# A change to a kernel

A Trainium2 kernel in raw Bass. Each change is traced through the code before it is run; then its result is given, and at the end why.

## The inputs

From the reference program:

~~~python
kernel_name = 'mk_seq_postln_d1_jaxref_r4_65d54b'
~~~

The reference program's inputs, by name, type and shape:

~~~text
L0_attn_x: float32 [8, 512, 256]
L0_attn_w_qkv: float32 [768, 256]
L0_attn_w_ky: float32 [256, 256]
L0_attn_w_proj: float32 [256, 256]
L0_ffn_w1_w: float32 [1024, 256]
L0_ffn_w1_s: float32 [1024]
L0_ffn_w2_w: float32 [1024, 256]
L0_ffn_w2_s: float32 [1024]
L0_ffn_h1_w: float32 [1024, 1024]
L0_ffn_h1_s: float32 [1024]
L0_ffn_h2_w: float32 [1024, 1024]
L0_ffn_h2_s: float32 [1024]
L0_ffn_w3_w: float32 [256, 1024]
L0_ffn_w3_s: float32 [256]
~~~

## The kernel

This version passes the check below. Parts that the changes do not touch are left out, as marked.

~~~python
import math
from contextlib import ExitStack
import numpy as np
import concourse.bass as bass
from concourse import mybir
F32 = mybir.dt.float32
F32R = mybir.dt.float32r
I32 = mybir.dt.int32
ALU = mybir.AluOpType
ACT = mybir.ActivationFunctionType
AX = mybir.AxisListType
P = 128
BATCH, T, D = 8, 512, 256
H, HD = 16, 16
F = 1024
TI = T // P
DT = D // P
FT = F // P
HU = H // 2
PAIRS = HU // 2
UNITS = 2 * BATCH
COPIES = 4
SW = 32
ONE, EXP = HD, HD + 1
USED = HD + 2
STEPS = PAIRS
# ... lines 27 to 33 left out
for _name, _kt, _cols in (("w1", DT, F), ("w2", DT, F), ("h1", FT, F), ("h2", FT, F), ("w3", FT, D)):
    FF_COLS[_name] = (_at, _kt, _cols)
    _at += _kt * _cols
FF_TOTAL = _at
PIECE = 512
PIECES = FF_TOTAL // PIECE
# ... lines 40 to 46 left out
class Unit:
    def __init__(self, batch, half):
        self.batch, self.half = batch, half
        self.index = 2 * batch + half
    def shift(self, n):
        half = self.half + n
        return Unit(self.batch + half // 2, half % 2)
FIRST_W = STEPS + LAG
FIRST_CHECK = 3
def reach(engine, sem, value):
    if isinstance(value, int) and value <= 0:
        return
    engine.wait_ge(sem, value)
def at_most(value, limit):
    return min(value, limit) if isinstance(value, int) else value
def reach_alone(engine, sem, value, passed):
    reach(engine, sem, value)
    engine.sem_inc(passed, 1)
def attention_phase(nc, a, x1, wf, differ_sum):
    with ExitStack() as ctx:
        def sb(name, shape, dt=F32):
            return ctx.enter_context(nc.sbuf_tensor(name, shape, dt))
        def sem(name):
            return ctx.enter_context(nc.semaphore(name))
        def bank(name):
            return ctx.enter_context(nc.psum_tensor(name, [P, 512], F32))
        y_bank = [bank("y_bank0"), bank("y_bank1")]
        w_bank = [bank("w_bank0"), bank("w_bank1"), bank("w_bank2")]
        acc = bank("acc_bank")
        flip = bank("flip_bank")
        misc = bank("misc_bank")
        w_hi = sb("w_hi", [P, DT, 4, D], F32R)
        w_lo = sb("w_lo", [P, DT, 4, D], F32R)
        wp_hi = sb("wp_hi", [P, DT, D], F32R)
        wp_lo = sb("wp_lo", [P, DT, D], F32R)
        ident = sb("ident", [P, P])
        tri = sb("tri", [P, 2, P])
        count = sb("count", [P, TI])
        sum_exp = sb("sum_exp", [P, SW])
# ... lines 86 to 92 stand in the diff
        k_hi, k_lo = sb("k_hi", [P, T], F32R), sb("k_lo", [P, T], F32R)
        qc_hi, qc_lo = sb("qc_hi", [P, T], F32R), sb("qc_lo", [P, T], F32R)
        q_stack = [sb(f"q_stack{t}", [P, PAIRS, T], F32R) for t in range(2)]
        ky_stack = [sb(f"ky_stack{t}", [P, PAIRS, T], F32R) for t in range(2)]
        k_stack = [sb(f"k_stack{t}", [P, PAIRS, T], F32R) for t in range(2)]
        qc_stack = [sb(f"qc_stack{t}", [P, PAIRS, T], F32R) for t in range(2)]
        v_stage = sb("v_stage", [P, TI, HU, HD])
        v_aug = [sb(f"v_aug{t}", [P, TI, HU, SW]) for t in range(2)]
        RING = 4
        e_ring, w_ring = sb("e_ring", [P, RING, W_COLS]), sb("w_ring", [P, RING, W_COLS])
        e_buf, w_buf = ([ring[:, i, :] for i in range(RING)] for ring in (e_ring, w_ring))
        w_raw = e_ring[:].rearrange("p r c -> p (r c)")[:, 0:DT * 4 * D].rearrange("p (k n c) -> p k n c", k=DT, n=4)
        wp_raw = w_buf[0][:, 0:DT * D].rearrange("p (k c) -> p k c", k=DT)
        acc_copy = sb("acc_copy", [P, T])
        acc_turned = sb("acc_turned", [P, TI, 2, 2, USED])
        agg = [sb(f"agg{t}", [P, TI, HU]) for t in range(2)]
        agg_eps = sb("agg_eps", [P, TI, 2 * HU])
        c_cols = sb("c_cols", [P, TI, 2 * HU])
        c_spread = sb("c_spread", [P, TI, 2, HD, PAIRS])
        att_raw = sb("att_raw", [P, TI, H, HD + 1])
        base = sb("base", [P, TI, H])
        v_sum = sb("v_sum", [P, TI, H, HD])
        base_v = sb("base_v", [P, TI, H, HD])
        att = base_v[:].rearrange("p i h d -> p i (h d)")
        base_sum = sb("base_sum", [P, TI, H])
# ... lines 118 to 124 stand in the diff
        var_eps, rstd, minus_half = sb("var_eps", [P, TI]), sb("rstd", [P, TI]), sb("minus_half", [P, TI])
        acc_zeroed = sem("acc_zeroed")
        made_once = sem("made_once")
        consts_in = sem("consts_in")
        kind_in = [sem(f"kind_in{n}") for n in range(4)]
        weights_hi, weights_lo = sem("weights_hi"), sem("weights_lo")
        xt_in = sem("xt_in")
        xn_in = sem("xn_in")
        xt_split = sem("xt_split")
        xt_hi_made = sem("xt_hi_made")
        k_ready, v_ready = sem("k_ready"), sem("v_ready")
        q_ready, ky_ready = sem("q_ready"), sem("ky_ready")
        k_hi_made, k_lo_made = sem("k_hi_made"), sem("k_lo_made")
        q_hi_made, q_lo_made = sem("q_hi_made"), sem("q_lo_made")
# ... lines 139 to 155 left out
        acc_kept = sem("acc_kept")
        agg_added, att_added = sem("agg_added"), sem("att_added")
        cols_step = sem("cols_step")
        spread_ready = sem("spread_ready")
        qc_made = sem("qc_made")
        qc_hi_made, qc_lo_made = sem("qc_hi_made"), sem("qc_lo_made")
        base_made = sem("base_made")
        v_sum_ready, v_sum_copied = sem("v_sum_ready"), sem("v_sum_copied")
        base_step = sem("base_step")
        att_step = sem("att_step")
        turned = sem("turned")
        turned_hi, turned_lo = sem("turned_hi"), sem("turned_lo")
        proj_ready = sem("proj_ready")
        res_made = sem("res_made")
# ... lines 170 to 176 stand in the diff
                          minus_half=minus_half, rstd=rstd)
        rows = [slice(64 * par, 64 * par + 64) for par in range(2)]
        block = ctx.enter_context(nc.Block())
        def tiles_of(c):
# ... lines 181 to 186 stand in the diff
        def run(slot, fori):
# ... lines 188 to 198 stand in the diff
            slot(Unit(BATCH + 1, 0), y=False, project=False, w=NONE, before=(False, False), out=BATCH - 1)
            slot(Unit(BATCH + 1, 1), y=False, project=False, w=NONE, before=(False, False), norm=BATCH - 1)
        def sums_of(s, y, w, before):
            return before if s == 0 else (y, s - 1 in w)
        @block.sync
        def _(sp):
            sp.dma_start(xt_raw[:], a["xt"][0]).then_inc(xt_in, 16)
            for n in range(4):
                sp.dma_start(w_raw[:, :, n, :], a["w4"][:, :, n, :]).then_inc(kind_in[n], 16)
            sp.dma_start(ident[:], a["ident"]).then_inc(consts_in, 16)
            sp.dma_start(wp_raw, a["wp"]).then_inc(consts_in, 16)
            sp.dma_start(tri[:], a["tri"]).then_inc(consts_in, 16)
            sp.dma_start(count[:], a["count"]).then_inc(consts_in, 16)
            def stack(dst, hi, lo, hi_made, lo_made, copies, used, u, sem):
                reach_alone(sp, hi_made, u.index + 1, sp_passed)
                reach(sp, used, 24 * (u.index - 1))
                for half, src in enumerate((hi, lo)):
                    if half == 1:
                        reach(sp, lo_made, u.index + 1)
                    for r in (r for r in range(COPIES) if copies[r] == half):
                        for par in range(2):
                            to = dst[u.half][64 * par + HD * r:64 * par + HD * r + HD, :, :]
                            sp.dma_start(to.bitcast(F32), src[64 * par:64 * par + 64, :].bitcast(F32)).then_inc(sem[u.half], 16)
            LEFT, RIGHT = (0, 0, 1, 1), (0, 1, 0, 1)
            def stack_q(u):
                stack(q_stack, q_hi, q_lo, q_hi_made, q_lo_made, RIGHT, y_scores, u, q_stacked)
            def stack_ky(u):
                stack(ky_stack, ky_hi, ky_lo, ky_hi_made, ky_lo_made, LEFT, y_scores, u, ky_stacked)
            def stack_qc(v):
# ... lines 228 to 270 stand in the diff
                nc.gpsimd.memset(v_aug[t][:, :, :, HD:SW], 0.0)
            nc.gpsimd.memset(minus_half[:], -0.5)
            nc.gpsimd.memset(sum_exp[:], 0.0).then_inc(made_once, 1)
            pool.wait_ge(made_once, 1)
            for t in range(2):
                nc.gpsimd.memset(v_aug[t][:, :, :, ONE:ONE + 1], 1.0)
            nc.gpsimd.memset(sum_exp[:, EXP:EXP + 1], 1.0).then_inc(made_once, 1)
            def mask(buf, done):
                for blocks in (buf[:, 0:1024].rearrange("p (b c) -> p b c", b=2)[:, :, 0:P],
                               buf[:, 896:1152].rearrange("p (b c) -> p b c", b=2)):
                    nc.gpsimd.affine_select(out=blocks, in_=blocks, compare_op=ALU.is_ge, fill=0.0, base=0,
                                            pattern=[[0, 2], [1, P]], channel_multiplier=-1).then_inc(done, 1)
            def mask_e(k, n):
                reach_alone(pool, e_clipped, HU * k.index + n + 1, pool_passed)
                mask(e_buf[n % RING], e_masked)
            def mask_w(u, n):
                reach_alone(pool, ln_done, HU * u.index + n + 1, pool_passed)
                mask(w_buf[n % RING], w_masked)
            def spread_values(u):
                reach(pool, v_staged, u.index + 1)
                reach_alone(pool, acc_done, step_of(u.shift(-2), PAIRS - 1) + 1, pool_passed)
# ... lines 292 to 301 left out
            def keep_sums(k, s, y, w):
                reach(pool, acc_kept, STEPS * k.index + s + 1)
# ... lines 304 to 313 left out
            def slot(k, y=True, w=ALL, before=(True, True), divide=None, norm=None, **_):
                for s in range(STEPS):
                    sums = sums_of(s, y, w, before)
                    summed = (k, s - 1) if s else (k.shift(-1), STEPS - 1)
                    for par in range(2):
                        if y:
                            mask_e(k, 2 * s + par)
                        if par == 0 and sums[1]:
                            u, m = weights_of(*summed)
                            mask_w(u, 2 * m + 1)
                        if par == 1 and s in w:
                            u, m = weights_of(k, s)
                            mask_w(u, 2 * m)
                        if par == 0 and s == 3 and y:
                            spread_values(k)
                        if par == 0 and s == 0 and divide is not None:
                            base_times(divide)
                        if par == 0 and s == 0 and norm is not None:
                            norm_root(nc, pool, norm, norm_tiles)
                    if any(sums):
                        keep_sums(*summed, *sums)
            run(slot, pool.Fori)
        @block.scalar
        def _(act):
            nc.scalar.preload_act_table_set("natural_log_exp_and_others")
            def weights_split(n):
                act.wait_ge(kind_in[n], 16)
                nc.scalar.copy(w_hi[:, :, n, :], w_raw[:, :, n, :]).then_inc(weights_hi, 1)
            def split_x(b):
                reach(act, xt_in, 16 * (b + 1))
                reach(act, v_ready, 2 * b)
                nc.scalar.copy(xt_hi[:], xt_raw[:]).then_inc(xt_hi_made, 1)
            def stack_free(stacked, u):
                reach(act, stacked[u.half], 16 * STACK_DMAS * (u.batch + 1))
            def q_split(u):
# ... lines 349 to 351 left out
                nc.scalar.mul(q_full[u.half][:], misc[:], HD ** -0.5)
                stack_free(q_stacked, u.shift(-1))
                nc.scalar.mul(q_hi[:], misc[:], HD ** -0.5).then_inc(q_hi_made, 1)
            def ky_split(u):
                reach(act, ky_ready, u.index + 1)
                stack_free(ky_stacked, u.shift(-1))
                nc.scalar.copy(ky_hi[:], misc[:]).then_inc(ky_hi_made, 1)
            def k_split(u):
                reach(act, k_ready, u.index + 1)
                stack_free(k_stacked, u.shift(-1))
                nc.scalar.copy(k_hi[:], misc[:]).then_inc(k_hi_made, 1)
            def v_copy(u):
                reach(act, v_ready, u.index + 1)
                reach(act, v_spread, u.index)
                nc.scalar.copy(v_stage[:].rearrange("p i h d -> p (i h d)"), misc[:]).then_inc(v_staged, 1)
            def exps(k, s, par):
                n = 2 * s + par
                reach(act, acc_done, STEPS * k.index + s - 1)
                for c, (at, cols) in enumerate(CHUNK_COLS):
                    reach(act, y_scores, 24 * k.index + 3 * n + c + 1)
                    nc.scalar.activation(e_buf[n % RING][:, at:at + cols], y_bank[(3 * n + c) % 2][:, 0:cols], ACT.Exp).then_inc(exp_done, 1)
# ... lines 373 to 376 left out
            def qc_split(v):
                reach(act, qc_made, v.index + 1)
                stack_free(qc_stacked, v.shift(-1))
                nc.scalar.copy(qc_hi[:], q_full[v.half][:]).then_inc(qc_hi_made, 1)
# ... lines 381 to 386 left out
            def v_sum_copy(v):
# ... lines 388 to 390 left out
                nc.scalar.copy(v_sum[:, :, HU * v.half:HU * v.half + HU, :],
                               misc[:].rearrange("p (i h d) -> p i h d", i=TI, h=HU)).then_inc(v_sum_copied, 1)
            def turn_hi(b, ct):
                reach(act, turned, 2 * b + ct + 1)
                nc.scalar.copy(att_hi[:, ct, :], misc[:]).then_inc(turned_hi, 1)
            def copy_sums(step):
                reach(act, acc_done, step + 1)
                reach(act, acc_flipped, step)
                nc.scalar.copy(acc_copy[:], acc[:]).then_inc(acc_copied, 1)
            def keep_flipped(step, agg_count, att_count):
                reach(act, acc_flipped, step + 1)
                reach(act, agg_added, agg_count)
                reach(act, att_added, att_count)
# ... lines 404 to 414 stand in the diff
                    summed = (k, s - 1) if s else (k.shift(-1), STEPS - 1)
                    if y:
                        exps(k, s, 0)
                    if s == 0 and out is not None:
                        turn_hi(out, 0)
                    if s == 2 and 2 in w:
                        v_sum_copy(k.shift(-1))
                    if sums[1]:
                        logs(*weights_of(*summed), 1)
                    if s == 0 and x is not None:
                        split_x(x)
                    if s == 0 and out is not None:
                        turn_hi(out, 1)
                    if s == 1 and 2 in w:
                        base_make(k.shift(-1))
                        qc_split(k.shift(-1))
                    if y:
                        exps(k, s, 1)
                    if s in w:
# ... lines 434 to 440 stand in the diff
                    if any(sums):
                        keep_flipped(step - 1, at_most(step - 1, UNITS * PAIRS), at_most(step - 1 - FIRST_W, UNITS * PAIRS))
            split_x(0)
            weights_split(0)
            weights_split(1)
            q_split(Unit(0, 0))
            weights_split(2)
            ky_split(Unit(0, 0))
            weights_split(3)
            k_split(Unit(0, 0))
            act.wait_ge(consts_in, 64)
            nc.scalar.copy(wp_hi[:], wp_raw).then_inc(weights_hi, 1)
            v_copy(Unit(0, 0))
            run(slot, act.Fori)
        @block.vector
        def _(dve):
# ... lines 457 to 465 left out
            def lo_of(lo, hi, made, count, then, scale=1.0):
                reach(dve, made, count)
                nc.vector.scalar_tensor_tensor(out=lo, in0=misc[:], scalar=scale, in1=hi.bitcast(F32),
# ... lines 469 to 484 left out
            def absolute(k, s, par):
                u, m = weights_of(k, s)
                n = 2 * m + par
                reach(dve, acc_done, STEPS * k.index + s - 1)
                for c, (at, cols) in enumerate(CHUNK_COLS):
                    reach(dve, w_scores, 24 * u.index + 3 * n + c + 1)
                    nc.vector.tensor_scalar(w_buf[n % RING][:, at:at + cols].bitcast(I32), w_bank[c][:, 0:cols].bitcast(I32),
# ... lines 492 to 507 left out
            def scale_q(v):
                reach(dve, spread_ready, v.index + 1)
                nc.vector.tensor_tensor(q_full[v.half][:], misc[:], q_full[v.half][:], ALU.mult).then_inc(qc_made, 1)
# ... lines 511 to 515 left out
            def normalise(b):
                start = ATT_STEPS * b
                reach(dve, att_added, 2 * PAIRS * (b + 1))
                reach(dve, base_step, 2 * (b + 1))
                reach(dve, turned, 2 * b)
                raw = att_raw[:].rearrange("p i h c -> p (i h) c")
                sums = base_v[:].rearrange("p i h d -> p (i h) d")
                nc.vector.scalar_tensor_tensor(out=att_den[:], in0=raw[:, :, ONE], scalar=EPS,
                                               in1=base_sum[:].rearrange("p i h -> p (i h)"),
                                               op0=ALU.add, op1=ALU.add).then_inc(att_step, 1)
                nc.vector.tensor_tensor(sums, sums, raw[:, :, 0:HD], ALU.add).then_inc(att_step, 1)
                reach(dve, att_step, start + 2)
                nc.vector.reciprocal(att_inv[:], att_den[:]).then_inc(att_step, 1)
                reach(dve, att_step, start + 3)
                nc.vector.tensor_tensor(sums, sums,
# ... lines 531 to 554 stand in the diff
                    if y:
                        clip(k, 2 * s)
                    if s == 0 and out is not None:
                        turn_lo(out, 0)
                    if s == 1 and 2 in w:
                        scale_q(k.shift(-1))
                    if s in w:
                        absolute(k, s, 0)
                    if s == 0 and out is not None:
                        turn_lo(out, 1)
                    if s == 0 and x is not None:
                        split_x(x)
                    if s == 1 and 2 in w:
                        qc_split(k.shift(-1))
                    if s in (2, 3) and out is not None:
                        residual(out, s - 2)
                    if s == 3 and divide is not None:
                        normalise(divide)
                    if y:
                        clip(k, 2 * s + 1)
                    if s in w:
                        absolute(k, s, 1)
                    if s == 1 and norm is not None:
                        norm_apply(nc, dve, norm, norm_tiles)
# ... lines 579 to 585 stand in the diff
            split_x(0)
            weights_split(0)
            weights_split(1)
            q_split(Unit(0, 0))
            weights_split(2)
            ky_split(Unit(0, 0))
            weights_split(3)
            k_split(Unit(0, 0))
            dve.wait_ge(weights_hi, 5)
            nc.vector.tensor_tensor(wp_lo[:], wp_raw, wp_hi[:].bitcast(F32), ALU.subtract).then_inc(weights_lo, 1)
            run(slot, dve.Fori)
        @block.tensor
        def _(pe):
            misc_readers = []
# ... lines 600 to 603 left out
            def three(out, left, right, first, last):
                (lh, ll), (rh, rl) = left, right
                nc.tensor.matmul(out, lh, rh, start=first, stop=False)
                nc.tensor.matmul(out, ll, rh, start=False, stop=False)
                return nc.tensor.matmul(out, lh, rl, start=False, stop=last)
            def project_t(u, kind, done):
                reach(pe, xt_split, u.batch + 1)
                m = slice(P * u.half, P * u.half + P)
                for kt in range(DT):
                    mm = three(misc[:], (w_hi[:, kt, kind, m], w_lo[:, kt, kind, m]),
                               (xt_hi[:, kt, :], xt_lo[:, kt, :]), kt == 0, kt == DT - 1)
# ... lines 615 to 624 left out
            def v_proj(u):
                take_misc((v_staged, u.index + 1))
                m = slice(P * u.half, P * u.half + P)
                for i in range(TI):
                    tok = slice(P * i, P * i + P)
                    for kt in range(DT):
                        mm = three(misc[:, tok], (xt_hi[:, kt, tok], xt_lo[:, kt, tok]),
                                   (w_hi[:, kt, 3, m], w_lo[:, kt, 3, m]), kt == 0, kt == DT - 1)
                mm.then_inc(v_ready, 1)
            def chunk(out, left, right, u, n, c):
                r, p = rows[n % 2], n // 2
                for at, j in tiles_of(c):
                    mm = nc.tensor.matmul(out[:, at:at + T - P * j], left[u.half][r, p, P * j:P * j + P],
# ... lines 638 to 664 left out
            def sum_keys(of, stationary, first, last):
                for turn, _ in enumerate(KEY_TILES[0]):
                    for par in range(2):
                        for g, key_tiles in enumerate(KEY_TILES):
                            j = key_tiles[turn]
                            at = SW * (2 * par + g)
                            mm = nc.tensor.matmul(acc[at:at + SW, P * j:T], stationary(j, par),
                                                  of(par)[:, W_AT[j]:W_AT[j] + T - P * j],
                                                  start=first and turn == 0, stop=last and turn == 1)
                return mm
            def sum_exps(k, s, alone):
                step = STEPS * k.index + s
# ... lines 677 to 681 left out
            def sum_weights(k, s, alone):
                u, m = weights_of(k, s)
                step = STEPS * k.index + s
# ... lines 685 to 695 left out
            def spread_c(v):
                take_misc((qc_made, v.index + 1))
                reach(pe, cols_step, 5 * (v.index + 1))
                for i in range(TI):
                    mm = nc.tensor.transpose(misc[:, P * i:P * i + P],
                                             c_spread[:, i, :, :, :].rearrange("p r d q -> p (r d q)"), ident[:])
                mm.then_inc(spread_ready, 1)
            def sum_values(v):
                take_misc((v_sum_copied, v.index + 1))
                reach(pe, v_spread, v.index + 1)
                out = misc[:].rearrange("p (i h d) -> p i h d", i=TI, h=HU)
                values = v_aug[v.half][:, :, :, 0:HD]
                mm = nc.tensor.matmul(misc[:], tri[:, 0, :], values.rearrange("p i h d -> p (i h) d"), start=True, stop=False)
                for i in range(1, TI):
                    for j in range(i):
                        mm = nc.tensor.matmul(misc[:, P * i:P * i + P], tri[:, 1, :], v_aug[v.half][:, j, :, 0:HD],
                                              start=False, stop=(i == TI - 1 and j == i - 1))
                mm.then_inc(v_sum_ready, 1)
            def turn(b, ct):
                take_misc((turned_lo, 2 * b + ct + 1))
                reach(pe, att_step, ATT_STEPS * (b + 1))
                for i in range(TI):
                    mm = nc.tensor.transpose(misc[:, P * i:P * i + P], att[:, i, P * ct:P * ct + P], ident[:])
                mm.then_inc(turned, 1)
            def project_out(b, half):
                take_misc((res_made, 2 * b + half + 1))
                reach(pe, turned_lo, 2 * (b + 1))
                for i2 in range(2):
                    i = 2 * half + i2
                    tok = slice(P * i, P * i + P)
                    for ct in range(DT):
                        mm = three(misc[:, D * i2:D * i2 + D], (att_hi[:, ct, tok], att_lo[:, ct, tok]),
                                   (wp_hi[:, ct, :], wp_lo[:, ct, :]), ct == 0, ct == DT - 1)
                mm.then_inc(proj_ready, 1)
            def slot(k, y=True, project=True, w=ALL, before=(True, True), out=None, first_in_loop=False, **_):
                if first_in_loop:
                    misc_readers[:] = [(v_staged, k.index + 1)]
                for s in range(STEPS):
                    sums = sums_of(s, y, w, before)
                    summed = (k, s - 1) if s else (k.shift(-1), STEPS - 1)
                    scores(k, s, 0, y, s in w)
                    if s == 0 and out is not None:
                        turn(out, 0)
                    if sums[0]:
                        sum_exps(*summed, not sums[1])
                    if s == 0 and out is not None:
                        turn(out, 1)
                    if s == 1 and 2 in w:
                        spread_c(k.shift(-1))
                    if s in (2, 3) and out is not None:
                        project_out(out, s - 2)
                    scores(k, s, 1, y, s in w)
                    if sums[1]:
                        sum_weights(*summed, not sums[0])
                    if project:
                        (ky_proj, q_proj, k_proj, v_proj)[s](k.shift(1))
                    if any(sums):
                        flip_sums(STEPS * k.index + s - 1)
            for n, proj in enumerate((q_proj, ky_proj, k_proj, v_proj)):
                pe.wait_ge(weights_lo, n + 1)
                proj(Unit(0, 0))
# ... lines 757 to 760 left out
            run(slot, pe.Fori)
def norm_statistics(nc, dve, b, s):
    base = LN_STEPS * b
    for i in range(TI):
        nc.vector.bn_stats(s["stats"][:, i, :], s["res"][:, i, :]).then_inc(s["ln_step"], 1)
    reach_alone(dve, s["ln_step"], base + TI, s["passed"])
# ... lines 767 to 773 left out
def norm_apply(nc, dve, b, s):
    reach(dve, s["root_made"], b + 1)
    for i in range(TI):
        nc.vector.tensor_scalar(s["res"][:, i, :], s["res"][:, i, :], s["mv"][:, i, 0:1], s["rstd"][:, i:i + 1],
                                ALU.subtract, ALU.mult).then_inc(s["ln_step"], 1)
def feed_forward_phase(nc, a, x1, wf, differ_sum, out):
    with ExitStack() as ctx:
        def sb(name, shape, dt=F32):
            return ctx.enter_context(nc.sbuf_tensor("f_" + name, shape, dt))
        def sem(name):
            return ctx.enter_context(nc.semaphore("f_" + name))
# ... lines 785 to 791 left out
        w = {n: w_all[:, at:at + kt * cols].rearrange("p (k m) -> p k m", k=kt) for n, (at, kt, cols) in FF_COLS.items()}
        scales = sb("scales", [P, 4, FT])
        s3 = sb("s3", [P, 2, D])
# ... lines 795 to 797 left out
        x_turn, x_res = sb("x_turn", [P, TI, D]), sb("x_res", [P, TI, D])
# ... lines 799 to 803 left out
        res = sb("res", [P, TI, D])
# ... lines 805 to 813 left out
        LAYER_TILES = 4 * FT
        f_ready = sem("f_ready")
        silu_done, gate_done = sem("silu_done"), sem("gate_done")
        gelu_done = sem("gelu_done")
        h_hi_made, h_split = sem("h_hi_made"), sem("h_split")
        y_ready, y_scaled = sem("y_ready"), sem("y_scaled")
        res_made = sem("res_made")
        ln_step, root_made, minus_half_made = sem("ln_step"), sem("root_made"), sem("minus_half_made")
        stored = sem("stored")
        sp_passed, dve_passed = sem("sp_passed"), sem("dve_passed")
        norm = dict(passed=dve_passed, ln_step=ln_step, root_made=root_made, res=res, stats=stats, mv=mv, var_eps=var_eps,
                          minus_half=minus_half, rstd=rstd)
        block = ctx.enter_context(nc.Block())
        @block.sync
# ... lines 828 to 837 stand in the diff
                if n == "w2":
                    for i in range(2):
                        sp.dma_start(s3[:, i, :], a["s3"].partition_broadcast(P)).then_inc(consts_in, 16)
            def load(c):
                reach_alone(sp, turned, 2 * c + 2, sp_passed)
                sp.dma_start(x_turn[:], x1[(c + 1) % BATCH]).then_inc(turn_in, 16)
                reach_alone(sp, res_made, 2 * c, sp_passed)
                sp.dma_start(x_res[:], x1[c]).then_inc(res_in, 16)
            def store(c):
                reach_alone(sp, ln_step, LN_STEPS * c + LN_STEPS, sp_passed)
                sp.dma_start(out[c].rearrange("(i p) d -> p i d", p=P), res[:]).then_inc(stored, 16)
            load(0)
            with sp.Fori(1, BATCH) as c:
                load(c)
                store(c - 1)
            store(BATCH - 1)
            sp.wait_ge(stored, 16 * BATCH)
        @block.gpsimd
        def _(pool):
            nc.gpsimd.memset(minus_half[:], -0.5).then_inc(minus_half_made, 1)
            pool.wait_ge(minus_half_made, 1)
            with pool.Fori(0, BATCH) as c:
                norm_root(nc, pool, c, norm)
        @block.scalar
        def _(act):
            def turn_hi(c, ct):
                act.wait_ge(turned, 2 * c + ct + 1)
                nc.scalar.copy(xt_hi[:, ct, :], turn_bank[ct][:]).then_inc(turned_hi, 1)
# ... lines 866 to 871 left out
            def gate_hi(c, m):
                act.wait_ge(gate_done, FT * c + m + 1)
                nc.scalar.copy(ha_hi[:, m, :], h_full[m % 2][:]).then_inc(h_hi_made, 1)
# ... lines 875 to 883 left out
            with act.Fori(0, BATCH) as c:
# ... lines 885 to 895 left out
        def _(dve):
            nc.vector.memset(ones[:], 1.0).then_inc(ones_made, 1)
            dve.wait_ge(differ_summed, 1)
            nc.vector.tensor_reduce(ones[0:1, 0:1], out_bank[0][0:1, 0:STEPS], AX.X, ALU.add).then_inc(total_made, 1)
# ... lines 900 to 918 left out
            def output(c, part):
                if part in (1, 2):
                    half = part - 1
                    two = slice(2 * half, 2 * half + 2)
                    reach(dve, stored, 16 * c)
                    dve.wait_ge(y_ready, 2 * c + half + 1)
                    nc.vector.tensor_tensor(res[:, two, :], out_bank[half][:].rearrange("p (i d) -> p i d", i=2), s3[:],
                                            ALU.mult).then_inc(y_scaled, 1)
                if part == 3:
                    dve.wait_ge(res_in, 16 * c + 16)
                    for half in range(2):
                        two = slice(2 * half, 2 * half + 2)
                        dve.wait_ge(y_scaled, 2 * c + half + 1)
                        nc.vector.tensor_tensor(res[:, two, :], res[:, two, :], x_res[:, two, :], ALU.add).then_inc(res_made, 1)
                if part == 4:
                    dve.wait_ge(res_made, 2 * c + 2)
                    norm_statistics(nc, dve, c, norm)
                if part == 6:
                    norm_apply(nc, dve, c, norm)
            def chunk(c, before=None):
                for m in range(FT):
# ... lines 940 to 942 left out
                    if before is not None:
                        output(before, m)
# ... lines 945 to 957 left out
            with dve.Fori(1, BATCH) as c:
                chunk(c, c - 1)
            for part in range(FT):
                output(BATCH - 1, part)
        @block.tensor
        def _(pe):
            pe.wait_ge(ones_made, 1)
            nc.tensor.matmul(out_bank[0][0:1, 0:STEPS], ones[:, 1:2], differ_sum[:], start=True,
# ... lines 966 to 973 left out
            def layers(dt):
                def both(out, weight, hi, lo, first, last, weight_left=True):
                    for n, half in enumerate((hi, lo)):
                        left, right = (weight, half) if weight_left else (half, weight)
                        mm = nc.tensor.matmul(out, left.bitcast(dt), right.bitcast(dt),
                                              start=first and n == 0, stop=last and n == 1)
                    return mm
                with pe.Fori(0, BATCH) as c:
                    pe.wait_ge(turned_lo, 2 * c + 2)
                    for m in range(FT):
                        for n, name in enumerate(("w1", "w2")):
# ... lines 985 to 989 left out
                            for kt in range(DT):
                                mm = both(f_bank[g % RING][:], w[name][:, kt, P * m:P * m + P],
                                          xt_hi[:, kt, :], xt_lo[:, kt, :], kt == 0, kt == DT - 1)
                            mm.then_inc(f_ready, 1)
                    for layer, (name, hi, lo) in enumerate((("h1", ha_hi, ha_lo), ("h2", hb_hi, hb_lo))):
                        pe.wait_ge(w_in[name], 16)
                        for m in range(FT):
# ... lines 997 to 1001 left out
                            for kt in range(FT):
                                if m == 0:
                                    pe.wait_ge(h_split, 3 * FT * c + FT * layer + kt + 1)
                                mm = both(f_bank[m % RING][:], w[name][:, kt, P * m:P * m + P],
                                          hi[:, kt, :], lo[:, kt, :], kt == 0, kt == FT - 1)
# ... lines 1007 to 1011 left out
                    for i in range(TI):
                        tok = slice(P * i, P * i + P)
                        for kt in range(FT):
                            if i == 0:
                                pe.wait_ge(h_split, 3 * FT * c + 2 * FT + kt + 1)
                            mm = both(out_bank[i // 2][:, D * (i % 2):D * (i % 2) + D], w["w3"][:, kt, :],
                                      ha_hi[:, kt, tok], ha_lo[:, kt, tok], kt == 0, kt == FT - 1, weight_left=False)
                        if i % 2:
                            mm.then_inc(y_ready, 1)
            turn(0)
            pe.wait_ge(inexact_made, 1)
            bits = pe.value_load(inexact[0:1, 0:1], min_val=0)
            with pe.If(bits == 0):
                layers(F32R)
            with pe.Else():
# ... lines 1027 to 1033 stand in the diff
def kernel(L0_attn_x, L0_attn_w_qkv, L0_attn_w_ky, L0_attn_w_proj, L0_ffn_w1_w, L0_ffn_w1_s, L0_ffn_w2_w,
           L0_ffn_w2_s, L0_ffn_h1_w, L0_ffn_h1_s, L0_ffn_h2_w, L0_ffn_h2_s, L0_ffn_w3_w, L0_ffn_w3_s):
    from concourse import bacc
    from concourse.bass_utils import run_bass_kernel_spmd
    def tiles(w):
        return w.T.reshape(-1, P, w.shape[0]).transpose(1, 0, 2)
    heads = np.arange(D).reshape(2, PAIRS, 2, HD)
    order = heads.transpose(0, 2, 3, 1).reshape(-1)
    wq, wk, wv = (L0_attn_w_qkv[D * i:D * i + D] for i in range(3))
    w4 = np.stack([tiles(w) for w in (wq[order], L0_attn_w_ky[order], wk[order], wv)], axis=2)
    x = L0_attn_x
    arrays = {
        "xt": x.transpose(0, 2, 1).reshape(BATCH, DT, P, T).transpose(0, 2, 1, 3),
        "xn": x.reshape(BATCH, TI, P, D).transpose(0, 2, 1, 3),
# ... lines 1048 to 1052 left out
        "wf": np.concatenate([tiles(w).reshape(P, -1) for w in
                              (L0_ffn_w1_w, L0_ffn_w2_w, L0_ffn_h1_w, L0_ffn_h2_w, L0_ffn_w3_w)], axis=1
                             ).reshape(P, PIECES, PIECE).transpose(1, 0, 2),
# ... lines 1056 to 1061 left out
    a = {n[3:]: nc.dram_tensor(n, v.shape, mybir.dt.from_np(v.dtype), kind="ExternalInput").ap() for n, v in arrays.items()}
    out = nc.dram_tensor("out", (BATCH, T, D), F32, kind="ExternalOutput").ap()
    build(nc, a, out)
    return run_bass_kernel_spmd(nc, [arrays], core_ids=[0]).results[0]["out"]
~~~

## The check

Each version is built for the chip and then run in the instruction-level simulator with its race detector on. The run must end, and the outputs must be finite and agree with the reference within bounds. A version can fail by a data race, a semaphore race, a deadlock, NaN or inf, wrong values, a read of memory that it has not written, or a refusal by the build. The simulator fills memory that was never written with NaN and refuses most reads of bytes that still belong to an earlier tile.

## Change 1, to the kernel above

~~~diff
--- before.py
+++ after.py
@@ -86,7 +86,6 @@
         xt_raw = sb("xt_raw", [P, DT, T])
         xt_hi = sb("xt_hi", [P, DT, T], F32R)
         xt_lo = sb("xt_lo", [P, DT, T], F32R)
-        x_nat = sb("x_nat", [P, TI, D])
         q_full = [sb(f"q_full{t}", [P, T]) for t in range(2)]
         q_hi, q_lo = sb("q_hi", [P, T], F32R), sb("q_lo", [P, T], F32R)
         ky_hi, ky_lo = sb("ky_hi", [P, T], F32R), sb("ky_lo", [P, T], F32R)
@@ -118,7 +117,8 @@
         att_den = sb("att_den", [P, TI * H])
         att_inv = sb("att_inv", [P, TI * H])
         att_hi, att_lo = sb("att_hi", [P, DT, T], F32R), sb("att_lo", [P, DT, T], F32R)
-        piece, piece_hi = sb("piece", [P, PIECE]), sb("piece_hi", [P, PIECE], F32R)
+        piece = [sb(f"piece{t}", [P, PIECE]) for t in range(2)]
+        piece_hi = sb("piece_hi", [P, PIECE], F32R)
         differ = sb("differ", [P, STEPS])
         res = sb("res", [P, TI, D])
         stats, mv = sb("stats", [P, TI, 6]), sb("mv", [P, TI, 2])
@@ -170,7 +170,8 @@
         ln_step = sem("ln_step")
         root_made = sem("root_made")
         x1_stored = sem("x1_stored")
-        piece_in, piece_split, piece_compared = sem("piece_in"), sem("piece_split"), sem("piece_compared")
+        piece_in = [sem(f"piece_in{t}") for t in range(2)]
+        piece_split, piece_compared = sem("piece_split"), sem("piece_compared")
         differ_added, wf_copied = sem("differ_added"), sem("wf_copied")
         pool_passed, sp_passed, dve_passed = sem("pool_passed"), sem("sp_passed"), sem("dve_passed")
         norm_tiles = dict(passed=dve_passed, ln_step=ln_step, root_made=root_made, res=res, stats=stats, mv=mv, var_eps=var_eps,
@@ -181,6 +182,9 @@
             return (((0, 0),), ((0, 1), (384, 3)), ((0, 2),))[c]
         def weights_of(k, s):
             return (k.shift(-2), s + LAG) if s < LAG else (k.shift(-1), s - LAG)
+        def landed(k, s):
+            f, of = (k.index - FIRST_CHECK, s - 1) if s else (k.index - FIRST_CHECK - 1, STEPS - 1)
+            return piece_in[of % 2], 32 * f + 16 * (of // 2) + 16
         def step_of(u, m):
             return STEPS * (u.index + 1) + LAG + m
         ALL, NONE = (0, 1, 2, 3), ()
@@ -188,11 +192,11 @@
             slot(Unit(0, 0), w=NONE, before=(False, False))
             slot(Unit(0, 1), w=(2, 3), before=(True, False), x=1)
             slot(Unit(1, 0))
-            slot(Unit(1, 1), x=2, divide=0, check=True)
+            slot(Unit(1, 1), x=2, divide=0, check="first")
             with fori(2, BATCH - 1) as j:
-                slot(Unit(j, 0), out=j - 2, first_in_loop=True, check=True)
-                slot(Unit(j, 1), x=j + 1, divide=j - 1, norm=j - 2, check=True)
-            slot(Unit(BATCH - 1, 0), out=BATCH - 3, first_in_loop=True)
+                slot(Unit(j, 0), out=j - 2, first_in_loop=True, check="mid")
+                slot(Unit(j, 1), x=j + 1, divide=j - 1, norm=j - 2, check="mid")
+            slot(Unit(BATCH - 1, 0), out=BATCH - 3, first_in_loop=True, check="last")
             slot(Unit(BATCH - 1, 1), project=False, divide=BATCH - 2, norm=BATCH - 3)
             slot(Unit(BATCH, 0), y=False, project=False, out=BATCH - 2)
             slot(Unit(BATCH, 1), y=False, project=False, w=(0, 1), before=(False, True), divide=BATCH - 1, norm=BATCH - 2)
@@ -228,43 +232,46 @@
                 stack(qc_stack, qc_hi, qc_lo, qc_hi_made, qc_lo_made, RIGHT, w_scores, v, qc_stacked)
             def stack_k(u):
                 stack(k_stack, k_hi, k_lo, k_hi_made, k_lo_made, LEFT, w_scores, u, k_stacked)
-            def load_piece(k, s):
+            def load_piece(k, s, check):
                 n = STEPS * (k.index - FIRST_CHECK) + s
-                reach_alone(sp, piece_compared, n, sp_passed)
-                sp.dma_start(piece[:], a["wf"][n]).then_inc(piece_in, 16)
-            def slot(k, y=True, project=True, w=ALL, x=None, divide=None, out=None, norm=None, check=False, **_):
+                if check != "last":
+                    reach_alone(sp, piece_compared, n - 1, sp_passed)
+                    reach_alone(sp, wf_copied, 16 * (n - 1), sp_passed)
+                    sp.dma_start(piece[s % 2][:], a["wf"][n]).then_inc(piece_in[s % 2], 16)
+                if check != "first" or s > 0:
+                    reach_alone(sp, *landed(k, s), sp_passed)
+                    sp.dma_start(wf[n - 1], piece[(s - 1) % 2][:]).then_inc(wf_copied, 16)
+            def slot(k, y=True, project=True, w=ALL, x=None, divide=None, out=None, norm=None, check=None, **_):
                 if x is not None:
                     reach_alone(sp, xt_split, x, sp_passed)
                     sp.dma_start(xt_raw[:], a["xt"][x]).then_inc(xt_in, 16)
                 if check:
-                    load_piece(k, 0)
+                    load_piece(k, 0, check)
                 if out is not None:
-                    reach_alone(sp, res_made, 2 * out, sp_passed)
-                    sp.dma_start(x_nat[:], a["xn"][out]).then_inc(xn_in, 16)
+                    reach_alone(sp, x1_stored, 16 * out, sp_passed)
+                    sp.dma_start(res[:], a["xn"][out]).then_inc(xn_in, 16)
                 if project:
                     stack_ky(k.shift(1))
-                if check:
-                    load_piece(k, 1)
+                if check and check != "last":
+                    load_piece(k, 1, check)
                 if 2 in w:
                     stack_qc(k.shift(-1))
                 if y:
                     stack_k(k)
-                if check:
-                    load_piece(k, 2)
+                if check and check != "last":
+                    load_piece(k, 2, check)
                 if project:
                     stack_q(k.shift(1))
                 if norm is not None:
                     reach_alone(sp, ln_step, LN_STEPS * (norm + 1), sp_passed)
                     sp.dma_start(x1[norm], res[:]).then_inc(x1_stored, 16)
-                if check:
-                    f = k.index - FIRST_CHECK
-                    sp.dma_start(wf[f], a["wf"].rearrange("(f s) p c -> f s p c", s=STEPS)[f]).then_inc(wf_copied, 16)
-                    load_piece(k, 3)
+                if check and check != "last":
+                    load_piece(k, 3, check)
             stack_q(Unit(0, 0))
             stack_ky(Unit(0, 0))
             run(slot, sp.Fori)
             sp.wait_ge(x1_stored, 16 * BATCH)
-            sp.wait_ge(wf_copied, 16 * PIECES // STEPS)
+            sp.wait_ge(wf_copied, 16 * PIECES)
         @block.gpsimd
         def _(pool):
             for t in range(2):
@@ -404,11 +411,11 @@
                 nc.scalar.copy(acc_turned[:].rearrange("p i r g c -> p i (r g) c"),
                                flip[:].rearrange("p (i g c) -> p i g c", i=TI, c=SW)[:, :, :, 0:USED]).then_inc(acc_kept, 1)
             def piece_halve(k, s):
-                n = STEPS * (k.index - FIRST_CHECK) + s
-                reach(act, piece_in, 16 * n + 16)
+                n = STEPS * (k.index - FIRST_CHECK) + s - 1
+                reach(act, *landed(k, s))
                 reach(act, piece_compared, n)
-                nc.scalar.copy(piece_hi[:], piece[:]).then_inc(piece_split, 1)
-            def slot(k, y=True, project=True, w=ALL, before=(True, True), x=None, out=None, check=False, **_):
+                nc.scalar.copy(piece_hi[:], piece[(s - 1) % 2][:]).then_inc(piece_split, 1)
+            def slot(k, y=True, project=True, w=ALL, before=(True, True), x=None, out=None, check=None, **_):
                 for s in range(STEPS):
                     step = STEPS * k.index + s
                     sums = sums_of(s, y, w, before)
@@ -434,7 +441,7 @@
                         logs(*weights_of(k, s), 0)
                     if any(sums):
                         copy_sums(step - 1)
-                    if check:
+                    if check and (check != "first" or s > 0) and (check != "last" or s == 0):
                         piece_halve(k, s)
                     if project:
                         (ky_split, q_split, k_split, v_copy)[s](k.shift(1))
@@ -531,24 +538,23 @@
                                         att_inv[:].unsqueeze(2).to_broadcast([P, TI * H, HD]), ALU.mult).then_inc(att_step, 1)
             def residual(b, half):
                 reach(dve, xn_in, 16 * (b + 1))
-                reach(dve, x1_stored, 16 * b)
                 reach(dve, proj_ready, 2 * b + half + 1)
                 two = slice(2 * half, 2 * half + 2)
-                nc.vector.tensor_tensor(res[:, two, :], misc[:].rearrange("p (i d) -> p i d", i=2), x_nat[:, two, :],
+                nc.vector.tensor_tensor(res[:, two, :], misc[:].rearrange("p (i d) -> p i d", i=2), res[:, two, :],
                                         ALU.add).then_inc(res_made, 1)
             def turn_lo(b, ct):
                 lo_of(att_lo[:, ct, :], att_hi[:, ct, :], turned_hi, 2 * b + ct + 1, turned_lo)
             def compare_piece(k, s):
-                f = k.index - FIRST_CHECK
-                reach(dve, piece_split, STEPS * f + s + 1)
+                f, of = (k.index - FIRST_CHECK, s - 1) if s else (k.index - FIRST_CHECK - 1, STEPS - 1)
+                reach(dve, piece_split, STEPS * f + of + 1)
                 reach(dve, differ_added, f + 1)
-                nc.vector.scalar_tensor_tensor(out=piece_hi[:], in0=piece[:], scalar=1.0, in1=piece_hi[:].bitcast(F32),
+                nc.vector.scalar_tensor_tensor(out=piece_hi[:], in0=piece[of % 2][:], scalar=1.0, in1=piece_hi[:].bitcast(F32),
                                                op0=ALU.mult, op1=ALU.not_equal,
-                                               accum_out=differ[:, s:s + 1]).then_inc(piece_compared, 1)
-                if s == STEPS - 1:
+                                               accum_out=differ[:, of:of + 1]).then_inc(piece_compared, 1)
+                if of == STEPS - 1:
                     reach(dve, piece_compared, STEPS * (f + 1))
                     nc.vector.tensor_tensor(differ_sum[:], differ_sum[:], differ[:], ALU.add).then_inc(differ_added, 1)
-            def slot(k, y=True, project=True, w=ALL, x=None, divide=None, out=None, norm=None, check=False, **_):
+            def slot(k, y=True, project=True, w=ALL, x=None, divide=None, out=None, norm=None, check=None, **_):
                 for s in range(STEPS):
                     if s == 1 and 2 in w:
                         factors(k.shift(-1))
@@ -579,7 +585,7 @@
                     if s == 3 and out is not None:
                         reach(dve, res_made, 2 * out + 2)
                         norm_statistics(nc, dve, out, norm_tiles)
-                    if check:
+                    if check and (check != "first" or s > 0) and (check != "last" or s == 0):
                         compare_piece(k, s)
                     if project and s < 3:
                         (ky_split, q_split, k_split)[s](k.shift(1))
@@ -828,10 +834,9 @@
         def _(sp):
             sp.dma_start(x_turn[:], x1[0]).then_inc(turn_in, 16)
             sp.dma_start(ident[:], a["ident"]).then_inc(ident_in, 16)
-            pieces = wf.rearrange("f s p c -> (f s) p c")
             for n, (at, kt, cols) in FF_COLS.items():
                 there = w_all[:, at:at + kt * cols].rearrange("p (n c) -> p n c", c=PIECE)
-                sp.dma_start(there.bitcast(F32), pieces[at // PIECE:(at + kt * cols) // PIECE].rearrange("n p c -> p n c")
+                sp.dma_start(there.bitcast(F32), wf[at // PIECE:(at + kt * cols) // PIECE].rearrange("n p c -> p n c")
                              ).then_inc(w_in[n], 16)
                 if n == "w1":
                     sp.dma_start(scales[:], a["scales"]).then_inc(consts_in, 16)
@@ -1027,7 +1032,7 @@
                 layers(F32)
 def build(nc, a, out):
     x1 = nc.dram_tensor("x1", [BATCH, P, TI, D], F32, kind="Internal").ap()
-    wf = nc.dram_tensor("wf_copy", [PIECES // STEPS, STEPS, P, PIECE], F32, kind="Internal").ap()
+    wf = nc.dram_tensor("wf_copy", [PIECES, P, PIECE], F32, kind="Internal").ap()
     with nc.sbuf_tensor("differ_sum", [P, STEPS], F32) as differ_sum:
         attention_phase(nc, a, x1, wf, differ_sum)
         feed_forward_phase(nc, a, x1, wf, differ_sum, out)
~~~

### Trace

1. Hunks in order.
- `x_nat` is removed.
- `piece` becomes two tensors. `piece_in` becomes two semaphores.
- `landed(k, s)` is new, and gives a semaphore and a value.
- `run` now passes `check` as "first", "mid" or "last". Unit(7,0) gains "last".
- SP: `load_piece` now loads piece n and stores piece n-1 to `wf`. The xn load goes to `res` behind `x1_stored`. The DRAM-to-DRAM copy is gone. The final wait is `16 * PIECES`.
- ACT: `piece_halve` works one piece behind.
- DVE: `residual` reads `res` in place and loses its `x1_stored` wait. `compare_piece` works one piece behind.
- Feed-forward phase and `build`: `wf` has shape [PIECES, P, PIECE].

2. Counts. The columns are 2·1024 + 2·1024 + 8·1024 + 8·1024 + 8·256 = 22528, so PIECES = 44. Checked units are index 3, then j = 2..6 with both halves (4..13), which is 11 units and 44 loads, n = 0..43. With "first", halving skips s = 0 and handles pieces 0, 1, 2. The mid units handle 3..42. "last" (index 14, s = 0) handles n = 4·11 + 0 - 1 = 43. ACT, DVE and the SP stores all use these limits, so each sees 44 pieces.

3. Does `landed` name the right count? For index 3, s = 1: f = 0, of = 0, giving `piece_in[0]`, 16, the first even load. For index 4, s = 0: f = 0, of = 3, giving `piece_in[1]`, 0 + 16 + 16 = 32, after loads 1 and 3. For index 9, s = 2: f = 6, of = 1, giving `piece_in[1]`, 192 + 0 + 16 = 208; piece 25 is the 13th odd one, 13·16 = 208. For index 14: f = 10, of = 3, giving 320 + 16 + 16 = 352 = 22·16. All agree, and since STEPS is even the parity of s equals that of n.

4. Can a `piece_in[t]` wait be met by a mixture of two loads? The Trainium skill's DMA page warns that two DMAs in flight on one semaphore can do that. Load n shares a semaphore with load n-2 and waits for `piece_compared` ≥ n-1, so piece n-2 is compared, hence halved, hence landed. Load n-1 is on the other semaphore. ACT's wait for piece n-1 also precedes load n+1, which needs `piece_compared` ≥ n. Only one load per semaphore is in flight.

5. Overwriting a piece buffer. The readers of piece n-2 are the ACT copy, the DVE compare and the SP store. Load n waits for `piece_compared` ≥ n-1, which follows `piece_split` from ACT, so both compute readers are complete. It also waits for `wf_copied` ≥ 16(n-1). Stores issued by then are 0..n-2, exactly n-1 of them, since store n-1 is issued after load n. So that wait needs every store, complete. For n = 0 the value is -1 or -16, and `reach` returns. For n = 1 both are 0. At "last" there is no load; store 43 may overlap store 42, but the buffers and DRAM rows differ, and `sp.wait_ge(wf_copied, 16 * PIECES)` = 704 demands both in full.

6. Does a store read bytes not yet landed? `reach_alone(sp, *landed(k, s), sp_passed)` stands just before `wf[n - 1], piece[(s - 1) % 2]`. For s = 0, (-1) % 2 = 1, the buffer of piece n-1 with of = 3. Correct buffer, and the unpacking yields four arguments. The indices of `wf[n - 1]` run 0..43.

7. `piece_hi` and `differ`. ACT waits `piece_compared` ≥ n before overwriting `piece_hi`, so piece n-1's compare has finished. DVE for index 4, s = 0: f = 0, of = 3, `piece_split` ≥ 4, `differ_added` ≥ 1, column 3, then `piece_compared` ≥ 4 and the add. At s = 1, f = 1 needs `differ_added` ≥ 2. The initial increment is in omitted lines, but the value wanted for group f is f + 1 as before. The last group, f = 10, is added at index 14, making 11 adds. Every column of `differ` is written before each add.

8. Could SP block the engines? `load_piece(k, 0)` waits for pieces through (k-1, of = 2), compared at the end of s = 3 of slot k-1; the old code awaited piece (k-1, 3), compared at that same point. `load_piece(k, 1)` needs 4f compared, reached at s = 0 of slot k, again the same program point. Loads 2 and 3 match s = 1 and s = 2 likewise. The extra waits depend only on DMAs already issued. In the opposite direction, DVE at (k, s) needs piece n-1, which is issued one call earlier than the old code required; (k, 0) needs load (k-1, 3), issued at the end of SP's slot k-1. At "last", SP has no compare wait. No cycle appears.

9. `res` as the DMA target. At Unit(j,0), out = j-2, SP waits `x1_stored` ≥ 16(j-2). Stores issued are norm = 0..j-3, which is j-2 of them, so all are complete. Each was issued after `ln_step` reached LN_STEPS(norm+1), so statistics and `norm_apply` for that batch are finished. For j = 2 the value is 0 and nothing used `res` earlier. The tail has (7,0) out 5 / (7,1) norm 5, (8,0) out 6 / (8,1) norm 6, (9,0) out 7 / (9,1) norm 7. The same counts hold, with 80, 96 and 112.

10. Is the removed `x1_stored` wait in `residual` still covered? `reach(dve, xn_in, 16 * (b + 1))` waits for the load that SP issued only after `x1_stored`, so the order is transitive. Only one xn load is in flight, since the next needs the store that follows this residual. The removed `res_made` wait on SP guarded `x_nat`; for `res`, the chain residual, `ln_step`, store, `x1_stored` is stronger. The pool's `norm_root` body is partly unseen; its visible products are the statistics' root, and DVE's apply waits on `root_made` before the store anyway.

11. Operand legality. `residual` has one PSUM input, `misc`, and one SBUF input, with its output on exactly the second input's pattern. The skill allows one PSUM tensor for VectorE. Same elements are read then written, in fp32.

12. DRAM and space. `wf[at // PIECE:...]` has dims n, p, c; piece boundaries 0, 4, 8, 24, 40, 44 match. Host `wf` is also [44, 128, 512], so the copy is the same layout. SBUF changes by -4096 + 2048 bytes per partition. One semaphore is added. The pool and PE slots absorb `check` by `**_`.

13. Weighing. No fault was met. The riskiest new access is the xn load into `res`, closed by `reach_alone(sp, x1_stored, 16 * out, sp_passed)`; next is reloading `piece` under its store, closed by the `wf_copied` wait. Residual doubt lies in omitted lines and in the extra runtime expressions in SP's loop. The forecast is a pass.

Verdict before the run: it passes the check (chance of passing: 88 in 100).

### Result

The version passed the check. It also gave the right result on a Trainium2 chip.

## Why change 1 passed

A near version failed with a semaphore race:

~~~text
SemaphoreRace: SP (I-234) waits for semaphore $165 piece_in >= 16, which can be met by SP (I-217) (incremented it to 16) and also by SP (I-232) (incremented it to 32): on hardware the wait may pass after either.
~~~

From that version to this one:

~~~diff
--- before.py
+++ after.py
@@ -171,5 +171,6 @@
         root_made = sem("root_made")
         x1_stored = sem("x1_stored")
-        piece_in, piece_split, piece_compared = sem("piece_in"), sem("piece_split"), sem("piece_compared")
+        piece_in = [sem(f"piece_in{t}") for t in range(2)]
+        piece_split, piece_compared = sem("piece_split"), sem("piece_compared")
         differ_added, wf_copied = sem("differ_added"), sem("wf_copied")
         pool_passed, sp_passed, dve_passed = sem("pool_passed"), sem("sp_passed"), sem("dve_passed")
@@ -182,4 +183,7 @@
         def weights_of(k, s):
             return (k.shift(-2), s + LAG) if s < LAG else (k.shift(-1), s - LAG)
+        def landed(k, s):
+            f, of = (k.index - FIRST_CHECK, s - 1) if s else (k.index - FIRST_CHECK - 1, STEPS - 1)
+            return piece_in[of % 2], 32 * f + 16 * (of // 2) + 16
         def step_of(u, m):
             return STEPS * (u.index + 1) + LAG + m
@@ -234,7 +238,7 @@
                     reach_alone(sp, piece_compared, n - 1, sp_passed)
                     reach_alone(sp, wf_copied, 16 * (n - 1), sp_passed)
-                    sp.dma_start(piece[s % 2][:], a["wf"][n]).then_inc(piece_in, 16)
+                    sp.dma_start(piece[s % 2][:], a["wf"][n]).then_inc(piece_in[s % 2], 16)
                 if check != "first" or s > 0:
-                    reach_alone(sp, piece_in, 16 * n, sp_passed)
+                    reach_alone(sp, *landed(k, s), sp_passed)
                     sp.dma_start(wf[n - 1], piece[(s - 1) % 2][:]).then_inc(wf_copied, 16)
             def slot(k, y=True, project=True, w=ALL, x=None, divide=None, out=None, norm=None, check=None, **_):
@@ -409,5 +413,5 @@
             def piece_halve(k, s):
                 n = STEPS * (k.index - FIRST_CHECK) + s - 1
-                reach(act, piece_in, 16 * n + 16)
+                reach(act, *landed(k, s))
                 reach(act, piece_compared, n)
                 nc.scalar.copy(piece_hi[:], piece[(s - 1) % 2][:]).then_inc(piece_split, 1)
~~~

The place most likely to break is the store of piece n-1, because load n is issued just before SP waits for piece n-1. In the near version both loads raised one `piece_in`. For n = 1 the wait was `16 * n` = 16. The message says SP (I-234) can be met by I-217 (to 16) or I-232 (to 32); these are likely loads 0 and 1.

The rule comes from the message and the Trainium skill's page "DMA: Bandwidth & Descriptors". A DMA's 16 increments come from engines that finish independently, so two loads in flight on one semaphore can reach 16 before the first has wholly landed.

Here `.then_inc(piece_in[s % 2], 16)` puts neighbouring loads on different semaphores. `landed` counts only those of one parity, for example 16 for piece 0 and 32 for piece 3. Two loads of the same parity never overlap: load n first passes `reach_alone(sp, piece_compared, n - 1, sp_passed)`. That means piece n-2 has been compared, hence halved, hence landed and waited for.

The kernel before the change kept one semaphore safely, since its load n waited for `piece_compared` to reach n, leaving one load in flight.

The trace in hindsight. The forecast was right. Step 4 decided it: it asked whether two loads could mix on one semaphore, and closed that with the parity split and the `piece_compared` wait. Step 3 confirmed the values 16, 32, 208 and 352. Step 7 left the first increment of `differ_added` to omitted lines, and step 10 left the body of `norm_root` partly unseen. The pass shows no fault there under the check, and the chip gave the right result. The doubt about runtime expressions in SP's loop is settled for the build.

To carry over. When a change prefetches the next DMA before waiting for the previous one, check that no load which a wait does not count raises that wait's semaphore while a load it counts is in flight, and recount the wait values for each semaphore.
